# First version of a five-engine software-pipelined three-layer graph-attention network kernel, with hand-placed semaphores, split float32r matmuls and a rolled steady-state loop

A Trainium2 kernel in raw Bass, reviewed for correctness before it was run.

## The reference

~~~python
import numpy as np
import jax
import jax.numpy as jnp
def _softmax(x, axis=-1):
    return jax.nn.softmax(x, axis=axis)
def _gelu(x):
    return jax.nn.gelu(x, approximate=True)
def _silu(x):
    return jax.nn.silu(x)
def _sigmoid(x):
    return jax.nn.sigmoid(x)
def _layernorm(x, axis=-1, eps=1e-05):
    m = jnp.mean(x, axis=axis, keepdims=True)
    v = jnp.var(x, axis=axis, keepdims=True)
    return (x - m) / jnp.sqrt(v + eps)
def _scatter_add(tgt, idx, src, axis=0):
    return tgt.at[idx].add(src)
def _segment_sum(src, seg, n):
    return jax.ops.segment_sum(src, seg, n)
kernel_name = 'mk_adj_preln_d1_adj_r2_758b52'
def setup_inputs(seed: int=0):
    np.random.seed(seed)
    _w = jnp.asarray
    def _rec_inputs():
        import jax
        import jax.numpy as jnp
        _gk = jax.random.key(seed)
        x = -0.0002928 + 1 * jax.random.normal(jax.random.fold_in(_gk, 1), (64, 128, 256), jnp.float32)
        _a = jax.random.bernoulli(jax.random.fold_in(_gk, 2), 0.125, (64, 128, 128))
        _a = jnp.logical_or(_a, jnp.swapaxes(_a, -1, -2))
        _a = jnp.logical_or(_a, jnp.eye(128, dtype=bool))
        adj = _a.astype(jnp.int32)
        return (x, adj)
    x, adj = _rec_inputs()
    def _L0_gnn_setup():
        import jax, jax.numpy as jnp
        import numpy as np
        L = 3
        D = 256
        B, N = (8, 512)
        EPS = 1e-05
        def layernorm(x, gamma, beta):
            mu = jnp.mean(x, axis=-1, keepdims=True)
            var = jnp.var(x, axis=-1, keepdims=True)
            return (x - mu) * jax.lax.rsqrt(var + EPS) * gamma + beta
        key = jax.random.key(seed)
        ks = jax.random.split(key, 12)
        s = 1.0 / np.sqrt(D)
        node_features = jax.random.normal(ks[0], (B, N, D), dtype=jnp.float32)
        adjacency_matrix = jax.random.randint(ks[1], (B, N, N), 0, 2, dtype=jnp.int32)
        return {'node_features': node_features, 'adjacency_matrix': adjacency_matrix, 'attn_w': jax.random.normal(ks[2], (L, 2 * D), dtype=jnp.float32) * (1.0 / np.sqrt(2 * D)), 'attn_b': jax.random.normal(ks[3], (L,), dtype=jnp.float32) * 0.01, 'W1': jax.random.normal(ks[4], (L, D, 4 * D), dtype=jnp.float32) * s, 'b1': jnp.zeros((L, 4 * D), dtype=jnp.float32), 'W2': jax.random.normal(ks[5], (L, 4 * D, D), dtype=jnp.float32) * (1.0 / np.sqrt(4 * D)), 'b2': jnp.zeros((L, D), dtype=jnp.float32), 'g1': jnp.ones((L, D), dtype=jnp.float32), 'beta1': jnp.zeros((L, D), dtype=jnp.float32), 'g2': jnp.ones((L, D), dtype=jnp.float32), 'beta2': jnp.zeros((L, D), dtype=jnp.float32)}
    _L0_gnn_all = _L0_gnn_setup()
    _L0_gnn_in = {k: v for k, v in _L0_gnn_all.items() if k in ('attn_w', 'attn_b', 'W1', 'b1', 'W2', 'b2', 'g1', 'beta1', 'g2', 'beta2')}
    del _L0_gnn_all
    return {'x': x, 'adj': adj, 'L0_gnn_attn_w': _L0_gnn_in['attn_w'], 'L0_gnn_attn_b': _L0_gnn_in['attn_b'], 'L0_gnn_W1': _L0_gnn_in['W1'], 'L0_gnn_b1': _L0_gnn_in['b1'], 'L0_gnn_W2': _L0_gnn_in['W2'], 'L0_gnn_b2': _L0_gnn_in['b2'], 'L0_gnn_g1': _L0_gnn_in['g1'], 'L0_gnn_beta1': _L0_gnn_in['beta1'], 'L0_gnn_g2': _L0_gnn_in['g2'], 'L0_gnn_beta2': _L0_gnn_in['beta2']}
def reference(x, adj, L0_gnn_attn_w, L0_gnn_attn_b, L0_gnn_W1, L0_gnn_b1, L0_gnn_W2, L0_gnn_b2, L0_gnn_g1, L0_gnn_beta1, L0_gnn_g2, L0_gnn_beta2):
    import jax
    import jax.numpy as jnp
    def _L0_gnn_ref(node_features, adjacency_matrix, attn_w, attn_b, W1, b1, W2, b2, g1, beta1, g2, beta2):
        import jax, jax.numpy as jnp
        import numpy as np
        L = 3
        D = 256
        B, N = (8, 512)
        EPS = 1e-05
        def layernorm(x, gamma, beta):
            mu = jnp.mean(x, axis=-1, keepdims=True)
            var = jnp.var(x, axis=-1, keepdims=True)
            return (x - mu) * jax.lax.rsqrt(var + EPS) * gamma + beta
        n = adjacency_matrix.shape[-1]
        mask = adjacency_matrix.astype(jnp.float32) + jnp.eye(n, dtype=jnp.float32) > 0
        x = node_features
        d = x.shape[-1]
        for l in range(attn_w.shape[0]):
            si = x @ attn_w[l, :d]
            sj = x @ attn_w[l, d:]
            scores = si[:, :, None] + sj[:, None, :] + attn_b[l]
            scores = jnp.where(scores >= 0, scores, 0.2 * scores)
            scores = jnp.where(mask, scores, -jnp.inf)
            attn = jax.nn.softmax(scores, axis=-1)
            agg = jnp.einsum('bij,bjd->bid', attn, x)
            h = layernorm(x + agg, g1[l], beta1[l])
            ff = jax.nn.gelu(h @ W1[l] + b1[l], approximate=False) @ W2[l] + b2[l]
            x = layernorm(h + ff, g2[l], beta2[l])
        return x
    h = jnp.maximum(_layernorm(x, axis=-1), 0.0)
    x = x + _L0_gnn_ref(h, adj, L0_gnn_attn_w, L0_gnn_attn_b, L0_gnn_W1, L0_gnn_b1, L0_gnn_W2, L0_gnn_b2, L0_gnn_g1, L0_gnn_beta1, L0_gnn_g2, L0_gnn_beta2)
    return x
_drawn_inputs = setup_inputs
def setup_inputs(seed=0):
    import zlib
    import numpy as np
    out = dict(_drawn_inputs(seed))
    spreads = {'L0_gnn_b1': (0.0, 0.1),
     'L0_gnn_b2': (0.0, 0.1),
     'L0_gnn_g1': (1.0, 0.2),
     'L0_gnn_beta1': (0.0, 0.1),
     'L0_gnn_g2': (1.0, 0.2),
     'L0_gnn_beta2': (0.0, 0.1)}
    factors = {'L0_gnn_attn_b': 174.29}
    for name, (base, spread) in spreads.items():
        noise = np.random.default_rng([zlib.crc32(name.encode()), seed]).standard_normal(out[name].shape)
        drawn = base * np.exp(spread * noise) if base else spread * noise
        out[name] = jnp.asarray(drawn.astype(out[name].dtype))
    for name, factor in factors.items():
        out[name] = (out[name] * factor).astype(out[name].dtype)
    return out
~~~

## The kernel

A first version; none has passed the check yet.

The kernel runs 64 graphs in 16 groups of four through a pre-norm, three attention-plus-FFN layers and a final residual. Item (layer l, group g) sits at slot 3g+4l, so that FFN, tail, attention and score work of different items overlap on five engines. Weights stay resident as float32r high and low parts and each FFN product takes three matmuls, for close to fp32 accuracy. Slots 7 to 42 are rolled into a hardware loop, with the wait counts written as functions of the item's ordinal or group.

~~~python
from collections import namedtuple
from contextlib import ExitStack
import concourse.bass as bass
from concourse import mybir
F32 = mybir.dt.float32
F32R = mybir.dt.float32r
I32 = mybir.dt.int32
ALU = mybir.AluOpType
ACT = mybir.ActivationFunctionType
AX_X = mybir.AxisListType.X
P = 128
GG = 4
TOK = GG * P
EPS = 1e-5
SLOPE = 0.2
BIG = 1e30
LOOP_FROM, LOOP_TO = 7, 43
HRING = 6
GRING = 4
HBANKS = 3
HI_ON_ACT = (0, 2, 4, 6)
Item = namedtuple("Item", "l g q before")
def build(nc, x, adj, attn_w, attn_b, W1, b1, W2, b2, g1, beta1, g2, beta2, out):
    G, N, D = x.shape
    L, _, H = W1.shape
    assert N == P and D == 2 * P and G % GG == 0
    NG = G // GG
    KD = D // P
    C = H // P
    LAST = 3 * (NG - 1) + 4 * (L - 1)
    def exists(s):
        return s >= 0 and 0 <= s // L - s % L < NG
    def ordinal(s):
        return sum(exists(t) for t in range(s))
    def item(s):
        if not exists(s):
            return None
        return Item(s % L, s // L - s % L, ordinal(s), ordinal(s - 4) if s % L else None)
    def loop_item(s, k):
        first, second = item(s), item(s + L)
        assert second.g == first.g + 1 and second.q == first.q + L
        linear = s % L and second.before == first.before + L
        before = k * L + first.before if linear else None
        return Item(s % L, k + first.g, k * L + first.q, before)
    def for_all_slots(eng, slot, first):
        for s in range(first, LOOP_FROM):
            slot(s, lambda d: item(s + d))
        with eng.Fori(0, (LOOP_TO - LOOP_FROM) // L) as k:
            for s in range(LOOP_FROM, LOOP_FROM + L):
                slot(s, lambda d: loop_item(s + d, k))
        for s in range(LOOP_TO, LAST + 2):
            slot(s, lambda d: item(s + d))
    def wait(eng, sem, n):
        if not isinstance(n, int) or n > 0:
            eng.wait_ge(sem, n)
    with ExitStack() as ctx:
        def sb(name, shape, dt=F32):
            return ctx.enter_context(nc.sbuf_tensor(name, shape, dt))
        def sem(name):
            return ctx.enter_context(nc.semaphore(name))
        w1hi = sb("w1hi", [P, L, KD, H], F32R)
        w1lo = sb("w1lo", [P, L, KD, H], F32R)
        w2hi = sb("w2hi", [P, L, C, D], F32R)
        w2lo = sb("w2lo", [P, L, C, D], F32R)
        hid_hi = sb("hid_hi", [P, HRING, TOK], F32R)
        hid_lo = sb("hid_lo", [P, HRING, TOK], F32R)
        gel = sb("gel", [P, GRING, TOK])
        ht32 = sb("ht32", [P, L, KD, TOK])
        ht_hi = sb("ht_hi", [P, KD, TOK], F32R)
        ht_lo = sb("ht_lo", [P, KD, TOK], F32R)
        xs = sb("xs", [P, L, GG, D])
        y2t = sb("y2t", [P, KD, TOK])
        stage = sb("stage", [P, 2, H])
        xres = stage[:, 0, :].rearrange("p (g d) -> p g d", g=GG)
        xout = stage[:, 1, :].rearrange("p (g d) -> p g d", g=GG)
        xraw = sb("xraw", [P, GG, D])
        adji = sb("adji", [P, L, GG, P], I32)
        scores = sb("scores", [P, 2, GG * P])
        pen = scores[:, 0].rearrange("p (g j) -> p g j", g=GG)
        sc = scores[:, 1].rearrange("p (g j) -> p g j", g=GG)
        junk = scores[:].rearrange("p a b -> p (a b)").bitcast(mybir.dt.bfloat16).rearrange(
            "p (n d) -> p n d", d=D)
        E = sb("E", [P, GG, P])
        ET = sb("ET", [P, GG, P])
        ident = sb("ident", [P, P])
        diag = sb("diag", [P, P])
        fence = sb("fence", [P, 1])
        attn_rows = sb("attn_rows", [P, L, 2, D])
        ln2_rows = sb("ln2_rows", [P, 2, L, D])
        attn_bias = sb("attn_bias", [P, L])
        NV = L * (C + 3 * KD)
        vec_rows = sb("vec_rows", [NV, P])
        vec = sb("vec", [P, NV])
        dots = sb("dots", [P, 2, GG])
        si = sb("si", [P, GG])
        mx = sb("mx", [P, GG])
        zm = sb("zm", [P, GG])
        mrow = sb("mrow", [P, GG])
        negm = sb("negm", [P, GG])
        den = sb("den", [P, GG])
        rden = sb("rden", [P, GG])
        halfs = sb("halfs", [P, GG])
        st = {n: sb(f"st{n}", [P, GG, 6]) for n in "012"}
        mv = {n: sb(f"mv{n}", [P, GG, 2]) for n in "012"}
        ve = {n: sb(f"ve{n}", [P, GG]) for n in "012"}
        rstd = {n: sb(f"rstd{n}", [P, GG]) for n in "012"}
        nmr = {n: sb(f"nmr{n}", [P, GG]) for n in "02"}
        def b1c(l, c): return vec[:, l * C + c:l * C + c + 1]
        def dcol(n, l, m):
            at = L * C + (n * L + l) * KD + m
            return vec[:, at:at + 1]
        def b2c(l, m): return dcol(0, l, m)
        def g1c(l, m): return dcol(1, l, m)
        def beta1c(l, m): return dcol(2, l, m)
        hbank = [ctx.enter_context(nc.psum_tensor(f"hbank{i}", [P, TOK], F32)) for i in range(HBANKS)]
        acc = [ctx.enter_context(nc.psum_tensor(f"acc{i}", [P, TOK], F32)) for i in range(KD)]
        turn = [ctx.enter_context(nc.psum_tensor(f"turn{i}", [P, TOK], F32)) for i in range(2)]
        sbank = ctx.enter_context(nc.psum_tensor("sbank", [P, TOK], F32))
        const_in = sem("const_in")
        const_set = sem("const_set")
        vec_turned = sem("vec_turned")
        vec_ready = sem("vec_ready")
        w_in = [sem(f"w_in{i}") for i in range(2)]
        w_hi = sem("w_hi")
        w_lo = sem("w_lo")
        adj_in = [sem(f"adj_in{l}") for l in range(L)]
        xraw_in = sem("xraw_in")
        xres_in = sem("xres_in")
        out_in_dram = sem("out_in_dram")
        ffn1_n = sem("ffn1_n")
        ffn2_n = sem("ffn2_n")
        agg_n = sem("agg_n")
        ytok_n = sem("ytok_n")
        sjb_n = sem("sjb_n")
        et_n = sem("et_n")
        zt_n = sem("zt_n")
        y2t_n = sem("y2t_n")
        pen_n = sem("pen_n")
        dots_n = sem("dots_n")
        si_n = sem("si_n")
        mask_n = sem("mask_n")
        mx_n = sem("mx_n")
        zm_n = sem("zm_n")
        mrow_n = sem("mrow_n")
        negm_n = sem("negm_n")
        z_n = sem("z_n")
        score_n = sem("score_n")
        rden_n = sem("rden_n")
        y1_n = sem("y1_n")
        z1_n = sem("z1_n")
        htlo_n = sem("htlo_n")
        hthi_v = sem("hthi_v")
        st_n = {n: sem(f"st{n}_n") for n in "012"}
        mv_n = {n: sem(f"mv{n}_n") for n in "012"}
        ve_n = {n: sem(f"ve{n}_n") for n in "012"}
        nmr_n = {n: sem(f"nmr{n}_n") for n in "02"}
        hi_v = sem("hi_v")
        lo_n = sem("lo_n")
        gelu_n = sem("gelu_n")
        hi_a = sem("hi_a")
        z2_n = sem("z2_n")
        ht32_n = sem("ht32_n")
        hthi_n = sem("hthi_n")
        exp_n = sem("exp_n")
        et_sb = sem("et_sb")
        x0_n = sem("x0_n")
        rstd_n = {n: sem(f"rstd{n}_n") for n in "012"}
        gam_n = sem("gam_n")
        x_n = sem("x_n")
        out_ready = sem("out_ready")
        block = ctx.enter_context(nc.Block())
        def group(t, g):
            return t.rearrange("(n g) p d -> n p g d", g=GG)[g]
        halves = [(l, w, h) for l in range(L) for w in range(2) for h in range(2)]
        def half_in_dram(l, w, h):
            if w == 0:
                return W1[l, h * P:(h + 1) * P, :]
            return W2[l].rearrange("(h c p) d -> h p c d", h=2, p=P)[h]
        def half_on_chip(parts, l, w, h):
            t = parts[w]
            return t[:, l, h, :] if w == 0 else t[:, l, h * (C // 2):(h + 1) * (C // 2), :]
        def half_staged(n, w):
            t = stage[:, n % 2, :]
            return t if w == 0 else t.rearrange("p (c d) -> p c d", d=D)
        @block.sync
        def _(sp):
            rows = 0
            for t, pieces in ((b1, C), (b2, KD), (g1, KD), (beta1, KD)):
                n = L * pieces
                sp.dma_start(vec_rows[rows:rows + n, :], t.rearrange("l (c p) -> (l c) p", p=P)).then_inc(const_in, 16)
                rows += n
            sp.dma_start(attn_rows[:], attn_w.rearrange("l (t d) -> l t d", t=2).partition_broadcast(P)).then_inc(const_in, 16)
            sp.dma_start(ln2_rows[:, 0], g2.partition_broadcast(P)).then_inc(const_in, 16)
            sp.dma_start(ln2_rows[:, 1], beta2.partition_broadcast(P)).then_inc(const_in, 16)
            sp.dma_start(attn_bias[:], attn_b.partition_broadcast(P)).then_inc(const_in, 16)
            def load_xraw(i, done):
                wait(sp, x0_n, done)
                sp.dma_start(xraw[:], group(x, i.g)).then_inc(xraw_in, 16)
            def load_adj(i, done):
                wait(sp, pen_n, done)
                sp.dma_start(adji[:, i.l], group(adj, i.g)).then_inc(adj_in[i.l], 16)
            def load_weights(n):
                l, w, h = halves[n]
                wait(sp, w_lo, n - 1)
                sp.dma_start(half_staged(n, w), half_in_dram(l, w, h)).then_inc(w_in[n % 2], 16)
            load_xraw(item(0), 0)
            for s in (0, 4, 8):
                if exists(s):
                    load_adj(item(s), 0)
            for n in range(4):
                load_weights(n)
            load_xraw(item(3), GG)
            for n in range(4, len(halves)):
                load_weights(n)
            def slot(s, at):
                if s % L == 1 and at(5):
                    load_xraw(at(5), GG * at(5).g)
                if s % L == 1 and at(1):
                    if s < LOOP_FROM:
                        sp.wait_ge(w_lo, len(halves))
                    wait(sp, out_ready, at(1).g)
                    sp.dma_start(xres, group(x, at(1).g)).then_inc(xres_in, 16)
                if at(4) and s + 4 > 8:
                    load_adj(at(4), at(1).q + 1 if at(1) else 0)
                if s % L == 0 and at(-1):
                    wait(sp, out_ready, at(-1).g + 1)
                    sp.dma_start(group(out, at(-1).g), xout).then_inc(out_in_dram, 16)
            for_all_slots(sp, slot, -1)
            sp.wait_ge(out_in_dram, 16 * NG)
        @block.gpsimd
        def _(pool):
            pool.memset(ident[:], 0.0).then_inc(const_set, 1)
            pool.memset(diag[:], -BIG).then_inc(const_set, 1)
            pool.memset(halfs[:], -0.5).then_inc(const_set, 1)
            pool.wait_ge(const_set, 3)
            for t, fill in ((ident, 1.0), (diag, BIG)):
                pool.affine_select(out=t[:], in_=t[:], compare_op=ALU.not_equal, fill=fill, base=0,
                                   pattern=[[-1, P]], channel_multiplier=1).then_inc(const_set, 1)
            pool.wait_ge(const_set, 5)
            pool.wait_ge(const_in, 16 * 8)
            def make_rstd(n, q):
                pool.wait_ge(ve_n[n], q + 1)
                pool.tensor_tensor(rstd[n][:], ve[n][:], halfs[:], ALU.pow).then_inc(rstd_n[n], 1)
            def next_x(i):
                t = xs[:, i.l + 1] if i.l < L - 1 else xout
                pool.wait_ge(z2_n, GG * (i.q + 1))
                pool.tensor_tensor(t, t, ln2_rows[:, 0, i.l].unsqueeze(1).to_broadcast([P, GG, D]),
                                   ALU.mult).then_inc(gam_n, 1)
                pool.wait_ge(gam_n, i.q + 1)
                pool.tensor_tensor(t, t, ln2_rows[:, 1, i.l].unsqueeze(1).to_broadcast([P, GG, D]),
                                   ALU.add).then_inc(x_n, 1)
                if i.l == L - 1:
                    pool.wait_ge(x_n, i.q + 1)
                    pool.wait_ge(xres_in, 16 * (i.g + 1))
                    pool.tensor_tensor(t, t, xres, ALU.add).then_inc(out_ready, 1)
            def slot(s, at):
                if at(1):
                    wait(pool, z1_n, GG * at(1).q)
                    make_rstd("1", at(1).q)
                if at(-1):
                    wait(pool, z2_n, GG * at(-1).q)
                    make_rstd("2", at(-1).q)
                    next_x(at(-1))
                if s % L == 0 and at(3):
                    wait(pool, x0_n, GG * at(3).g)
                    make_rstd("0", at(3).g)
            for_all_slots(pool, slot, -3)
        @block.vector
        def _(dve):
            dve.wait_ge(const_in, 16 * 8)
            dve.wait_ge(vec_turned, 1)
            dve.tensor_copy(vec[:], sbank[:, 0:NV]).then_inc(vec_ready, 1)
            dve.wait_ge(vec_ready, 1)
            def split_weights(l):
                for n in range(4 * l, 4 * l + 4):
                    dve.wait_ge(w_hi, n + 1)
                    dve.tensor_tensor(half_on_chip((w1lo, w2lo), *halves[n]), half_staged(n, halves[n][1]),
                                      half_on_chip((w1hi, w2hi), *halves[n]).bitcast(F32),
                                      ALU.subtract).then_inc(w_lo, 1)
            def stats(n, q, src, ready=None, per=1):
                for g in range(GG):
                    if ready and g % per == 0:
                        dve.wait_ge(ready, (GG // per) * q + g // per + 1)
                    dve.bn_stats(st[n][:, g], src(g)).then_inc(st_n[n], 1)
                dve.wait_ge(st_n[n], GG * (q + 1))
                dve.memset(fence[:], 0.0)
                for g in range(GG):
                    dve.bn_aggr(mv[n][:, g], st[n][:, g]).then_inc(mv_n[n], 1)
                dve.wait_ge(mv_n[n], GG * (q + 1))
                dve.tensor_scalar(ve[n][:], mv[n][:, :, 1], EPS, None, ALU.add).then_inc(ve_n[n], 1)
            def minus_mean(n, q):
                dve.wait_ge(rstd_n[n], q + 1)
                dve.scalar_tensor_tensor(out=nmr[n][:], in0=mv[n][:, :, 0], scalar=-1.0, in1=rstd[n][:],
                                         op0=ALU.mult, op1=ALU.mult).then_inc(nmr_n[n], 1)
            def split(i, c):
                hi, lo, g32 = hid_hi[:, c % HRING], hid_lo[:, c % HRING], gel[:, c % GRING]
                if c >= HRING:
                    dve.wait_ge(ffn2_n, C * i.q + c - HRING + 1)
                if c in HI_ON_ACT:
                    dve.wait_ge(hi_a, len(HI_ON_ACT) * i.q + HI_ON_ACT.index(c) + 1)
                else:
                    dve.wait_ge(gelu_n, C * i.q + c + 1)
                    if c < HRING:
                        wait(dve, ffn2_n, C * i.q)
                    mine = [n for n in range(C) if n not in HI_ON_ACT]
                    dve.tensor_copy(hi, g32).then_inc(hi_v, 1)
                    dve.wait_ge(hi_v, len(mine) * i.q + mine.index(c) + 1)
                dve.tensor_tensor(lo, g32, hi.bitcast(F32), ALU.subtract).then_inc(lo_n, 1)
            def residual(i):
                wait(dve, ytok_n, 2 * i.q)
                dve.wait_ge(ffn2_n, C * (i.q + 1))
                for m in range(KD):
                    dve.scalar_tensor_tensor(out=y2t[:, m], in0=acc[m][:], scalar=b2c(i.l, m),
                                             in1=ht32[:, i.l, m], op0=ALU.add, op1=ALU.add).then_inc(y2t_n, 1)
            def node_dots(i):
                if i.l == 0:
                    dve.wait_ge(x0_n, GG * (i.g + 1))
                else:
                    dve.wait_ge(x_n, i.before + 1)
                wait(dve, sjb_n, i.q)
                wait(dve, exp_n, GG * i.q)
                for t in (1, 0):
                    for g in range(GG):
                        last = dve.tensor_tensor_reduce(junk[:, GG * t + g], xs[:, i.l, g], attn_rows[:, i.l, t], 1.0, 0.0,
                                                        ALU.mult, ALU.add, dots[:, t, g:g + 1])
                last.then_inc(dots_n, 1)
            def add_bias(i):
                dve.wait_ge(dots_n, i.q + 1)
                dve.tensor_scalar(si[:], dots[:, 0], attn_bias[:, i.l:i.l + 1], None, ALU.add).then_inc(si_n, 1)
            def penalty(i):
                dve.wait_ge(adj_in[i.l], 16 * (i.g + 1))
                dve.wait_ge(dots_n, i.q + 1)
                dve.scalar_tensor_tensor(out=pen[:], in0=adji[:, i.l], scalar=2 * BIG,
                                         in1=diag[:].unsqueeze(1).to_broadcast([P, GG, P]),
                                         op0=ALU.mult, op1=ALU.add).then_inc(pen_n, 1)
            def masked(i):
                dve.wait_ge(pen_n, i.q + 1)
                dve.wait_ge(sjb_n, i.q + 1)
                dve.tensor_tensor(sc[:], pen[:], sbank[:].rearrange("p (g j) -> p g j", g=GG),
                                  ALU.min).then_inc(mask_n, 1)
                dve.wait_ge(mask_n, i.q + 1)
                dve.tensor_reduce(mx[:], sc[:], AX_X, ALU.max).then_inc(mx_n, 1)
                dve.wait_ge(si_n, i.q + 1)
                dve.wait_ge(mx_n, i.q + 1)
                dve.tensor_tensor(sc[:], sc[:], si[:].unsqueeze(2).to_broadcast([P, GG, P]),
                                  ALU.add).then_inc(z_n, 1)
                dve.tensor_tensor(zm[:], mx[:], si[:], ALU.add).then_inc(zm_n, 1)
            def leaky(i):
                dve.wait_ge(z_n, i.q + 1)
                dve.scalar_tensor_tensor(out=sc[:], in0=sc[:], scalar=SLOPE, in1=sc[:],
                                         op0=ALU.mult, op1=ALU.max).then_inc(score_n, 1)
                dve.wait_ge(zm_n, i.q + 1)
                dve.scalar_tensor_tensor(out=mrow[:], in0=zm[:], scalar=SLOPE, in1=zm[:],
                                         op0=ALU.mult, op1=ALU.max).then_inc(mrow_n, 1)
                dve.wait_ge(mrow_n, i.q + 1)
                dve.tensor_scalar(negm[:], mrow[:], -1.0, None, ALU.mult).then_inc(negm_n, 1)
            def attend(i):
                dve.wait_ge(exp_n, GG * (i.q + 1))
                dve.reciprocal(rden[:], den[:]).then_inc(rden_n, 1)
                dve.wait_ge(rden_n, i.q + 1)
                for g in range(GG):
                    if g % 2 == 0:
                        dve.wait_ge(agg_n, 2 * i.q + g // 2 + 1)
                    dve.scalar_tensor_tensor(out=xs[:, i.l, g], in0=acc[g // 2][:, (g % 2) * D:(g % 2 + 1) * D],
                                             scalar=rden[:, g:g + 1], in1=xs[:, i.l, g],
                                             op0=ALU.mult, op1=ALU.add).then_inc(y1_n, 1)
            def norm1(i):
                dve.wait_ge(rstd_n["1"], i.q + 1)
                for g in range(GG):
                    dve.tensor_scalar(xs[:, i.l, g], xs[:, i.l, g], mv["1"][:, g, 0:1], rstd["1"][:, g:g + 1],
                                      ALU.subtract, ALU.mult).then_inc(z1_n, 1)
            def h_low(i, f):
                for m in range(KD):
                    dve.wait_ge(hthi_n, KD * i.q + m + 1)
                    if f and m == 0:
                        dve.wait_ge(ffn1_n, C * (f.q + 1))
                    dve.tensor_tensor(ht_lo[:, m], ht32[:, i.l, m], ht_hi[:, m].bitcast(F32),
                                      ALU.subtract).then_inc(htlo_n, 1)
            def slot(s, at):
                f, t, b, a = at(0), at(-1), at(1), at(2)
                p = at(3) if s % L == 0 else None
                if t: residual(t)
                if a:
                    node_dots(a)
                    penalty(a)
                if f: split(f, 0)
                if b:
                    attend(b)
                    stats("1", b.q, lambda g: xs[:, b.l, g], y1_n, 1)
                if f: split(f, 1)
                if t:
                    stats("2", t.q, lambda g: turn[g // 2][:, (g % 2) * D:(g % 2 + 1) * D], ytok_n, 2)
                if a: add_bias(a)
                if f: split(f, 2)
                if b: norm1(b)
                if t: minus_mean("2", t.q)
                if f: split(f, 3)
                if a: masked(a)
                if f: split(f, 4)
                if a: leaky(a)
                if f: split(f, 5)
                if p:
                    dve.wait_ge(xraw_in, 16 * (p.g + 1))
                    stats("0", p.g, lambda g: xraw[:, g])
                if b: h_low(b, f)
                if f: split(f, 6)
                if p: minus_mean("0", p.g)
                if f: split(f, 7)
                if s in (-1, 1, 2):
                    split_weights(max(s, 0))
            for_all_slots(dve, slot, -3)
        @block.scalar
        def _(act):
            act.wait_ge(vec_ready, 1)
            def round_weights(l):
                for n in range(4 * l, 4 * l + 4):
                    act.wait_ge(w_in[n % 2], 16 * (n // 2 + 1))
                    act.copy(half_on_chip((w1hi, w2hi), *halves[n]), half_staged(n, halves[n][1])).then_inc(w_hi, 1)
            def gelu(i, c):
                act.wait_ge(ffn1_n, C * i.q + c + 1)
                wait(act, lo_n, C * i.q + c - GRING + 1)
                act.activation(gel[:, c % GRING], hbank[c % HBANKS][:], ACT.Gelu, bias=b1c(i.l, c)).then_inc(gelu_n, 1)
            def high(i, c):
                if c not in HI_ON_ACT:
                    return
                act.wait_ge(gelu_n, C * i.q + c + 1)
                if c < HRING:
                    wait(act, ffn2_n, C * i.q)
                else:
                    act.wait_ge(ffn2_n, C * i.q + c - HRING + 1)
                act.copy(hid_hi[:, c % HRING], gel[:, c % GRING]).then_inc(hi_a, 1)
            def norm2(i, f):
                t = xs[:, i.l + 1] if i.l < L - 1 else xout
                act.wait_ge(nmr_n["2"], i.q + 1)
                if f and i.l < L - 1:
                    act.wait_ge(zt_n, KD * (f.q + 1))
                if i.l == L - 1:
                    wait(act, out_in_dram, 16 * i.g)
                for g in range(GG):
                    act.activation(t[:, g], turn[g // 2][:, (g % 2) * D:(g % 2 + 1) * D], ACT.Identity,
                                   bias=nmr["2"][:, g:g + 1], scale=rstd["2"][:, g:g + 1]).then_inc(z2_n, 1)
            def h_high(i, f):
                for m in range(KD):
                    act.wait_ge(zt_n, KD * i.q + m + 1)
                    act.activation(ht32[:, i.l, m], turn[m][:], ACT.Identity, bias=beta1c(i.l, m),
                                   scale=g1c(i.l, m)).then_inc(ht32_n, 1)
                for m in range(KD):
                    act.wait_ge(ht32_n, KD * i.q + m + 1)
                    if f and m == 0:
                        act.wait_ge(ffn1_n, C * (f.q + 1))
                    act.copy(ht_hi[:, m], ht32[:, i.l, m]).then_inc(hthi_n, 1)
            def exps(i):
                act.wait_ge(score_n, i.q + 1)
                act.wait_ge(negm_n, i.q + 1)
                wait(act, et_n, i.q)
                wait(act, rden_n, i.q)
                for g in range(GG):
                    act.activation(E[:, g], sc[:, g], ACT.Exp, bias=negm[:, g:g + 1],
                                   accum_out=den[:, g:g + 1]).then_inc(exp_n, 1)
            def et_out(i):
                act.wait_ge(et_n, i.q + 1)
                wait(act, agg_n, 2 * i.q)
                act.copy(ET[:].rearrange("p g j -> p (g j)"), sbank[:]).then_inc(et_sb, 1)
            def first_x(i, f):
                act.wait_ge(nmr_n["0"], i.g + 1)
                if f:
                    act.wait_ge(zt_n, KD * (f.q + 1))
                for g in range(GG):
                    act.activation(xs[:, 0, g], xraw[:, g], ACT.Relu, bias=nmr["0"][:, g:g + 1],
                                   scale=rstd["0"][:, g:g + 1]).then_inc(x0_n, 1)
            def slot(s, at):
                f, t, b, a = at(0), at(-1), at(1), at(2)
                p = at(3) if s % L == 0 else None
                if f:
                    for c in range(6):
                        gelu(f, c)
                        if c: high(f, c - 1)
                if t: norm2(t, f)
                if f:
                    gelu(f, 6)
                    high(f, 5)
                    gelu(f, 7)
                if b: h_high(b, f)
                if f: high(f, 6)
                if a: exps(a)
                if f: high(f, 7)
                if a: et_out(a)
                if p: first_x(p, f)
                if s in (-1, 1, 2):
                    round_weights(max(s, 0))
            for_all_slots(act, slot, -3)
        @block.tensor
        def _(pe):
            pe.wait_ge(const_in, 16 * 8)
            pe.wait_ge(const_set, 5)
            pe.transpose(sbank[:, 0:NV], vec_rows[:], ident[0:NV, 0:NV]).then_inc(vec_turned, 1)
            pe.wait_ge(vec_ready, 1)
            def ffn1(i, c):
                if c == 0:
                    pe.wait_ge(htlo_n, KD * (i.q + 1))
                wait(pe, gelu_n, C * i.q + max(c - HBANKS + 1, 0))
                at_c = slice(c * P, (c + 1) * P)
                for k in range(KD):
                    for n, (w, v) in enumerate(((w1hi, ht_hi), (w1hi, ht_lo), (w1lo, ht_hi))):
                        mm = pe.matmul(hbank[c % HBANKS][:], w[:, i.l, k, at_c], v[:, k],
                                       start=k == 0 and n == 0, stop=k == KD - 1 and n == 2)
                mm.then_inc(ffn1_n, 1)
            def ffn2(i, c):
                pe.wait_ge(lo_n, C * i.q + c + 1)
                for n, (w, v) in enumerate(((w2hi, hid_hi), (w2hi, hid_lo), (w2lo, hid_hi))):
                    for m in range(KD):
                        mm = pe.matmul(acc[m][:], w[:, i.l, c, m * P:(m + 1) * P], v[:, c % HRING],
                                       start=c == 0 and n == 0, stop=c == C - 1 and n == 2)
                mm.then_inc(ffn2_n, 1)
            def aggregate(i, t):
                if t:
                    pe.wait_ge(y2t_n, KD * (t.q + 1))
                pe.wait_ge(et_sb, i.q + 1)
                for g in range(GG):
                    mm = pe.matmul(acc[g // 2][:, (g % 2) * D:(g % 2 + 1) * D], ET[:, g], xs[:, i.l, g],
                                   start=True, stop=True)
                    if g % 2:
                        mm.then_inc(agg_n, 1)
            def y2_back(i):
                pe.wait_ge(y2t_n, KD * (i.q + 1))
                for g in range(GG):
                    for m in range(KD):
                        mm = pe.transpose(turn[g // 2][:, (g % 2) * D + m * P:(g % 2) * D + (m + 1) * P],
                                          y2t[:, m, g * P:(g + 1) * P], ident[:])
                    if g % 2:
                        mm.then_inc(ytok_n, 1)
            def sj_rows(i):
                pe.wait_ge(dots_n, i.q + 1)
                wait(pe, et_sb, i.q)
                for g in range(GG):
                    mm = pe.transpose(sbank[:, g * P:(g + 1) * P], dots[:, 1, g:g + 1].to_broadcast([P, P]), ident[:])
                mm.then_inc(sjb_n, 1)
            def z1_turn(i, t):
                pe.wait_ge(z1_n, GG * (i.q + 1))
                if t:
                    pe.wait_ge(z2_n, GG * (t.q + 1))
                for m in range(KD):
                    for g in range(GG):
                        mm = pe.transpose(turn[m][:, g * P:(g + 1) * P], xs[:, i.l, g, m * P:(m + 1) * P], ident[:])
                    mm.then_inc(zt_n, 1)
            def e_turn(i):
                pe.wait_ge(exp_n, GG * (i.q + 1))
                for g in range(GG):
                    mm = pe.transpose(sbank[:, g * P:(g + 1) * P], E[:, g], ident[:])
                mm.then_inc(et_n, 1)
            def slot(s, at):
                f, t, b, a = at(0), at(-1), at(1), at(2)
                if s == 0:
                    pe.wait_ge(w_lo, 4)
                if s == 4:
                    pe.wait_ge(w_lo, 4 * L)
                if f: ffn1(f, 0)
                if t: y2_back(t)
                if f: ffn1(f, 1)
                if b: aggregate(b, t)
                if f:
                    ffn1(f, 2)
                    ffn1(f, 3)
                if a: sj_rows(a)
                if f:
                    for c in range(4, 8):
                        ffn1(f, c)
                if b: z1_turn(b, t)
                if f:
                    if b:
                        pe.wait_ge(y1_n, GG * (b.q + 1))
                    elif t:
                        pe.wait_ge(y2t_n, KD * (t.q + 1))
                    for c in range(4):
                        ffn2(f, c)
                if a: e_turn(a)
                if f:
                    for c in range(4, 8):
                        ffn2(f, c)
            for_all_slots(pe, slot, -3)
_INS = ["x", "adj"] + ["L0_gnn_" + n for n in
                       ("attn_w", "attn_b", "W1", "b1", "W2", "b2", "g1", "beta1", "g2", "beta2")]
def kernel(**inputs):
    import numpy as np
    import concourse.bacc as bacc
    from concourse.bass_utils import run_bass_kernel_spmd as run
    nc = bacc.Bacc("TRN2", target_bir_lowering=False, num_devices=1)
    arrays, args = {}, []
    for name in _INS:
        a = np.ascontiguousarray(inputs[name])
        arrays[f"in_{name}_dram"] = a
        args.append(nc.dram_tensor(f"in_{name}_dram", a.shape, mybir.dt.from_np(a.dtype), kind="ExternalInput").ap())
    shape = arrays["in_x_dram"].shape
    args.append(nc.dram_tensor("out_dram", shape, F32, kind="ExternalOutput").ap())
    build(nc, *args)
    return run(nc, [arrays], core_ids=[0]).results[0]["out_dram"]
~~~

## The check

The check is the build for the chip, then a run in the instruction-level simulator with its race detector on. The run must end, and the outputs must be finite and agree with the reference within bounds. The ways it can end:

A. it passes
B. a data race: two accesses to the same memory (SBUF, PSUM or DRAM) that nothing orders, a PSUM bank conflict among them
C. a semaphore race: a wait that different increments can meet, or an increment or clear that is not ordered with a wait and can change what the wait sees
D. deadlock or hang: instructions wait on each other for ever, whether the build finds the cycle, the simulator stops, or the run times out
E. NaN or inf turns up in an output or on the way
F. wrong values: finite, but they differ from the reference by more than the check allows
G. a read of memory that was never written or still holds another tile's data, or an access out of bounds
H. the build refuses the kernel: no space, an operand or instruction that the hardware rules do not allow, or a check of the builder such as low-precision accumulation
I. the chip stops the program with an error

## The review, before the run

**Schedule.** `exists(s)` gives items at s = 0 (0,0), 3 (0,1), 4 (1,0), 6 (0,2), 7 (1,1), 8 (2,0), 9 (0,3) and so on, 48 in all. Ordinals are 0, 1, 2, 3, 4, 5, 6. Inside the loop, offsets from 7..9 reach items 6..13. All of them exist and advance by one group and three ordinals per trip, so the asserts in `loop_item` hold. `before` is linear for items 10 and 11, the only places where the loop uses it.

**Adjacency loads, the least trusted place.** The SP queue preloads `for s in (0, 4, 8)`, which are the three layers of group 0. Later loads come from `if at(4) and s + 4 > 8`, which first fires at slot 5, for item 9. Items 3, 6 and 7 are in neither set, so nobody loads their adjacency.

The reader is `penalty`, with `dve.wait_ge(adj_in[i.l], 16 * (i.g + 1))`. In DVE slot 1, `a` is item 3 (l=0, g=1), so it waits for `adj_in[0]` to reach 32. Only item 0's load has raised it, to 16. The next increment on that semaphore is item 9's load in SP slot 5.

SP cannot get there, for three reasons.
- Weight load n=7 waits `w_lo >= 6`. DVE raises that in `split_weights(1)`, at the end of slot 1, behind the blocked `penalty`. SP therefore stops inside its weight prologue, before any of its slots.
- Slot 4 would wait `x0_n >= 12`, which is ACT's slot 3. ACT must first pass `exps(item 3)`, which waits for DVE scores.
- Slot 5 would itself wait `pen_n >= 4`, which needs the missing penalties.

The prologue order means that widening the slot condition alone would not help. Item 3's adjacency has to be issued before the weight loads that wait on slot 1.

**Does anything break before slot 1?**
- Constants: eight DMAs on `const_in` against `16 * 8`. DVE sees `diag` through `vec_turned`, because PE waited for `const_set >= 5`. Safe.
- Slot -3: `ve_n`, `rstd_n["0"]`, `nmr_n["0"]` and `x0_n` form a chain, and reuse of `rstd` is gated by `x0_n`. Safe.
- Slot -2: `junk` covers `pen` and `sc`. `penalty` waits `dots_n`, and the next `node_dots` waits `exp_n`. `sbank` passes vec, sj, mask, E transpose and ET copy in semaphore order. Safe.
- Slot -1: `attend` overwrites `xs` only after `agg_n` covers that pair of graphs. `norm1`, `z1_turn`, `h_high` and `h_low` are chained. Weights 0..3 use two stage halves, guarded by `w_lo >= n-1`. Safe.
- Slot 0: ffn1 c reuses its bank after `gelu_n >= c-2`. gelu c reuses `gel` after `lo_n >= c-3`. Chunks 6 and 7 wait `ffn2_n >= 1` and `>= 2`. PE reaches ffn2 once `gelu_n >= 5`. No cycle. `first_x` overwrites `xs[:, 0]` only after `zt_n >= 2`.
- Slot 1 up to `penalty`: `residual` waits `ffn2_n >= 8`; `node_dots` waits `x0_n >= 8`, `sjb_n >= 1` and `exp_n >= 4`. All are met.

**Space.** SBUF comes to about 209.5 kB per partition. The Trainium skill's SBUF page leaves about 208 KiB (212,992 bytes), so it fits narrowly. PSUM uses exactly 3+2+2+1 = 8 banks. About 64 semaphores are declared.

**Operands.** No DVE instruction takes two PSUM tensors, and GpSimd touches only SBUF. Float32r operands are written by engine instructions with float32r outputs. The bf16 output of `tensor_tensor_reduce` is scratch with an fp32 accumulator; together with GpSimd `pow` it is the remaining build doubt.

**Numerics.** The mask gives sj or -1e30, and the row maximum keeps exp bounded. The diagonal is always admitted, and the row maximum itself gives exp(0), so `den` is at least about 1.

**Chances.** A 2%, B 3%, C 2%, D 84%, E 1%, F 2%, G 1%, H 4%, I 1%.

Forecast: D

## The result

The version deadlocked.

~~~text
DeadlockException: Deadlock detected!
simulate(): machine quiescent with 36 timeline(s) still parked — deadlock:
  core 0 I-198: parked on SemWait { wait: SyncWait { sync_type: semaphore, id: 145, ant_name: Some("ve2_n"), wait_mode: sem_ge_imm, wait_value: Some(1), wait_reg: None }, receive_overhead_ns: 35 }
  core 0 I-200: parked on DeviceAcquire { device: Engine { engine: Pool, component: WAIT_STAGE }, role: OTHER, parts: DeviceParts { mask: 65535, mode: 0 } }
  core 0 I-202: parked on DeviceAcquire { device: Engine { engine: Pool, component: WAIT_STAGE }, role: OTHER, parts: DeviceParts { mask: 65535, mode: 0 } }
  core 0 I-204: parked on DeviceAcquire { device: Engine { engine: Pool, component: WAIT_STAGE }, role: OTHER, parts: DeviceParts { mask: 65535, mode: 0 } }
  core 0 I-2448: parked on SemWait { wait: SyncWait { sync_type: semaphore, id: 147, ant_name: Some("nmr2_n"), wait_mode: sem_ge_imm, wait_value: Some(1), wait_reg: None }, receive_overhead_ns: 8 }
  core 0 I-2449: parked on DeviceAcquire { device: Engine { engine: Activation, component: WAIT_STAGE }, role: OTHER, parts: DeviceParts { mask: 65535, mode: 0 } }
  core 0 I-2450: parked on DeviceAcquire { device: Engine { engine: Activation, component: WAIT_STAGE }, role: OTHER, parts: DeviceParts { mask: 65535, mode: 0 } }
  core 0 I-2451: parked on DeviceAcquire { device: Engine { engine: Activation, component: WAIT_STAGE }, role: OTHER, parts: DeviceParts { mask: 65535, mode: 0 } }
  core 0 I-2454: parked on DeviceAcquire { device: Engine { engine: Activation, component: WAIT_STAGE }, role: OTHER, parts: DeviceParts { mask: 65535, mode: 0 } }
  core 0 I-3625: parked on DeviceAcquire { device: Engine { engine: PE, component: WAIT_STAGE }, role: OTHER, parts: DeviceParts { mask: 65535, mode: 0 } }
  core 0 I-3625: parked on SemWait { wait: SyncWait { sync_type: semaphore, id: 155, ant_name: Some("exp_n"), wait_mode: sem_ge_imm, wait_value: Some(8), wait_reg: None }, receive_overhead_ns: 29 }
  core 0 I-3626: parked on DeviceAcquire { device: Engine { engine: PE, component: WAIT_STAGE }, role: OTHER, parts: DeviceParts { mask: 65535, mode: 0 } }
  core 0 I-3627: parked on DeviceAcquire { device: Engine { engine: PE, component: WAIT_STAGE }, role: OTHER, parts: DeviceParts { mask: 65535, mode: 0 } }
  core 0 I-3628: parked on DeviceAcquire { device: Engine { engine: PE, component: WAIT_STAGE }, role: OTHER, parts: DeviceParts { mask: 65535, mode: 0 } }
  core 0 I-3630: parked on DeviceAcquire { device: Engine { engine: PE, component: WAIT_STAGE }, role: OTHER, parts: DeviceParts { mask: 65535, mode: 0 } }
[cut]
~~~

## The repair

A later version passed the same check. Against the failing version:

~~~diff
--- before.py
+++ after.py
@@ -210,18 +210,19 @@
             for n in range(4):
                 load_weights(n)
             load_xraw(item(3), GG)
-            for n in range(4, len(halves)):
-                load_weights(n)
             def slot(s, at):
                 if s % L == 1 and at(5):
                     load_xraw(at(5), GG * at(5).g)
                 if s % L == 1 and at(1):
-                    if s < LOOP_FROM:
-                        sp.wait_ge(w_lo, len(halves))
                     wait(sp, out_ready, at(1).g)
                     sp.dma_start(xres, group(x, at(1).g)).then_inc(xres_in, 16)
-                if at(4) and s + 4 > 8:
+                if at(4) and at(1):
                     load_adj(at(4), at(1).q + 1 if at(1) else 0)
+                if s in (1, 2):
+                    for n in range(4 * s, 4 * s + 4):
+                        load_weights(n)
+                if s == LOOP_FROM - 1:
+                    sp.wait_ge(w_lo, len(halves))
                 if s % L == 0 and at(-1):
                     wait(sp, out_ready, at(-1).g + 1)
                     sp.dma_start(group(out, at(-1).g), xout).then_inc(out_in_dram, 16)
~~~

## Which parts matter

Each of these was run through the same check:

- only the part of the repair at lines 213 to 214 (from `for n in range(4, len(halves)):`) of the failing version: deadlocked, as before
- only the part of the repair at lines 219 to 225 (from `if s < LOOP_FROM:`) of the failing version: deadlocked, as before

## Why

**The fault.** The SP queue preloads adjacency only for `for s in (0, 4, 8)`, the three layers of group 0. Later loads are gated by `if at(4) and s + 4 > 8`, which first fires at SP slot 5, for item 9. Items 3, 6 and 7 fall between the two rules, so their adjacency is never loaded.

**Where each side stands.** In DVE slot 1, `a` is item 3 (layer 0, group 1, ordinal 1). The order there is `residual(t)`, `node_dots(a)`, `penalty(a)`, then `stats("2", …)`, and `split_weights` at the very end. `penalty` waits `adj_in[0] >= 32`, and only item 0's load has raised it, to 16.

On SP, weight loads 4 to 11 stand in the prologue, ahead of slot -1. Load n waits `w_lo >= n - 1`. `split_weights(0)` in DVE slot -1 brings `w_lo` to 4, so loads 4 and 5 pass and load 6 waits for 5. The fifth increment belongs to `split_weights(1)`, behind DVE's blocked `penalty`. SP therefore never reaches its slots.

**How the message follows.**
- PE is parked on `exp_n` with value 8. Only `e_turn` waits on `exp_n` in the PE stream, and `GG * (q + 1) = 8` gives ordinal 1, so this is item 3 in slot 1.
- To get there PE passed `y2_back` and `sj_rows`, so DVE had finished `residual` for item 0 and `node_dots` for item 3.
- Pool is parked on `ve2_n >= 1` (`make_rstd("2", 0)` in slot 1), so DVE had not finished `stats("2", 0)`.
- ACT is parked on `nmr2_n >= 1` (`norm2` of item 0), which DVE's `minus_mean("2", 0)` supplies later still.

That leaves DVE between `node_dots` and the end of `stats("2")`. In that stretch the adjacency wait in `penalty` is the one that nothing can satisfy.

**The repair.** By the code, three of its pieces are needed together.
- `if at(4) and at(1)` loads adjacency whenever the same layer's previous group exists, since slots s+4 and s+1 lie one group apart. It covers item 3 in slot -1, item 6 in slot 2 and item 7 in slot 3. It waits for that previous item's penalty before overwriting `adji[:, l]`.
- Removing `for n in range(4, len(halves))` from the prologue lets SP reach slot -1 before it needs `w_lo` above 4.
- `if s in (1, 2)` reissues those loads in the slots where ACT and DVE round and split them.

The runs of parts agree. With only the prologue loads removed, item 3's adjacency is still never issued, and weights 4 to 11 are not loaded at all. With only the slot changes, item 3's load sits in slot -1, behind the prologue load that waits for DVE slot 1. Both deadlocked. The two parts together passed the check, and they supply the missing data, so this is a cure.

**Not part of the deadlock.** `sp.wait_ge(w_lo, len(halves))` moves to slot 6. In the failing version it could never execute. It needed `at(1)` in a slot with s % 3 = 1, whose first case is slot 7, and that slot is not below `LOOP_FROM`. The new place guards the reuse of `stage` by `xres`. Whether leaving it dead would have been reported as a race is not run.

**Not settled.** The DVE and SP entries are not among the lines shown before the cut, so their exact waits are inferred from the code and from the other three engines.

## On a chip

The chip would hang too: the code leaves DVE waiting for a count that no reachable DMA supplies, and the engines meet only through semaphores. The Trainium skill's page on debugging hangs names an unsatisfiable set of semaphore waits as a usual cause of a kernel hang, which ends in an execution timeout. No chip run is shown.

## The review in hindsight

The review named the right letter and the right cause. The deciding step was to list the items that exist (0, 3, 4, 6, 7, 8, 9) and compare them with both loading rules, which left 3, 6 and 7 uncovered. It then set DVE's `adj_in[0]` wait of 32 against a supply of 16. Its statement that "widening the slot condition alone would not help" fits the run of the second part, which changed that condition and more and still deadlocked; the condition alone was not run.

Some details could be closer. It gave "Weight load n=7 waits `w_lo >= 6`" as its ground for saying that SP stops in the prologue. That wait is as stated and the conclusion is right, but SP stops one load earlier: n=6 waits for 5, and only four increments exist by then. Evaluating `wait(sp, w_lo, n - 1)` for each n from 4 upward shows it.

It also named `exps(item 3)` as what ACT must pass first. That is true, but ACT halts before that in the same slot, at `norm2` of item 0, because `stats("2")` follows the blocked `penalty` on DVE; the tool's `nmr2_n` line confirms this.

Finally, it did not notice that the `w_lo` wait under `if s < LOOP_FROM` could never execute; in the later version the same wait guards `stage`.

## What to carry to other kernels

When a pipeline preloads some items in a prologue and loads the rest under a slot condition, list every item by number and check that exactly one of the two rules covers it. Then place each load in its queue's program order, and check that no earlier wait in that queue depends on work behind the consumer of that load. Here each half of the repair alone still deadlocked, because one cured the missing loads and the other their position in the queue.
